# Block 2 stage schedule: y-split prefetch two stages ahead, with score and value steps split and reordered

A Trainium2 kernel in raw Bass, reviewed for correctness before it was run.

## The reference

~~~python
import numpy as np
import jax
import jax.numpy as jnp
def _softmax(x, axis=-1):
    return jax.nn.softmax(x, axis=axis)
def _gelu(x):
    return jax.nn.gelu(x, approximate=True)
def _silu(x):
    return jax.nn.silu(x)
def _sigmoid(x):
    return jax.nn.sigmoid(x)
def _layernorm(x, axis=-1, eps=1e-05):
    m = jnp.mean(x, axis=axis, keepdims=True)
    v = jnp.var(x, axis=axis, keepdims=True)
    return (x - m) / jnp.sqrt(v + eps)
def _scatter_add(tgt, idx, src, axis=0):
    return tgt.at[idx].add(src)
def _segment_sum(src, seg, n):
    return jax.ops.segment_sum(src, seg, n)
kernel_name = 'mk_perceiver_d1_seqx_r4_e076cb'
def setup_inputs(seed: int=0):
    np.random.seed(seed)
    _w = jnp.asarray
    def _rec_inputs():
        import jax
        import jax.numpy as jnp
        _rk = jax.random.key(seed)
        x = 0.002226 + 0.9996 * jax.random.normal(jax.random.fold_in(_rk, 1), (16, 64, 256), jnp.float32)
        _lenS = 64 - jax.random.randint(jax.random.fold_in(_rk, 7), (16,), 0, max(1, 64 // 4) + 1, jnp.int32)
        _lenS2 = 1601 - jax.random.randint(jax.random.fold_in(_rk, 8), (16,), 0, max(1, 1601 // 4) + 1, jnp.int32)
        _ctx_1024P = jax.random.normal(jax.random.fold_in(_rk, 11), (16, 16, 256), jnp.float32)
        _ctx_1024c = jax.random.dirichlet(jax.random.fold_in(_rk, 511), 0.3 * jnp.ones((16,), jnp.float32), (16, 1601))
        _ctx_1024t = jnp.einsum('bsk,bkd->bsd', _ctx_1024c, _ctx_1024P)
        _ctx_1024t = _ctx_1024t * jax.lax.rsqrt(jnp.mean(jnp.square(_ctx_1024t)) + 1e-12) * 0.953939
        ctx_1024 = -0.000125008 + 0.999885 * (_ctx_1024t + 0.3 * jax.random.normal(jax.random.fold_in(_rk, 611), (16, 1601, 256), jnp.float32))
        _validS = jnp.arange(64)[None, :] < _lenS[:, None]
        _validS2 = jnp.arange(1601)[None, :] < _lenS2[:, None]
        _causal = jnp.tril(jnp.ones((64, 64), dtype=bool))
        mask_BxS2_bk0 = jnp.logical_not(jnp.broadcast_to(_validS2[:, :], (16, 1601)))
        return (x, ctx_1024, mask_BxS2_bk0)
    x, ctx_1024, mask_BxS2_bk0 = _rec_inputs()
    def _L0_xattn_setup():
        import jax, jax.numpy as jnp
        import numpy as np
        EPS = 1e-05
        def layer_norm(x, g, b):
            mu = jnp.mean(x, axis=-1, keepdims=True)
            var = jnp.mean((x - mu) ** 2, axis=-1, keepdims=True)
            return (x - mu) * jax.lax.rsqrt(var + EPS) * g + b
        key = jax.random.key(seed)
        ks = jax.random.split(key, 8)
        b, n, l, D = (8, 1024, 64, 256)
        heads, dim_head = (16, 64)
        inner = heads * dim_head
        x = jax.random.normal(ks[0], (b, n, D), dtype=jnp.float32)
        latents = jax.random.normal(ks[1], (b, l, D), dtype=jnp.float32)
        mask = jax.random.randint(ks[2], (b, n), 0, 2) > 0
        Wq = jax.random.normal(ks[3], (D, inner), dtype=jnp.float32) * D ** (-0.5)
        Wkv = jax.random.normal(ks[4], (D, 2 * inner), dtype=jnp.float32) * D ** (-0.5)
        Wout = jax.random.normal(ks[5], (inner, D), dtype=jnp.float32) * inner ** (-0.5)
        g1 = jnp.ones((D,), jnp.float32)
        b1 = jnp.zeros((D,), jnp.float32)
        g2 = jnp.ones((D,), jnp.float32)
        b2 = jnp.zeros((D,), jnp.float32)
        return {'x': x, 'latents': latents, 'mask': mask, 'g1': g1, 'b1': b1, 'g2': g2, 'b2': b2, 'Wq': Wq, 'Wkv': Wkv, 'Wout': Wout}
    _L0_xattn_all = _L0_xattn_setup()
    _L0_xattn_in = {k: v for k, v in _L0_xattn_all.items() if k in ('g1', 'b1', 'g2', 'b2', 'Wq', 'Wkv', 'Wout')}
    del _L0_xattn_all
    def _L0_attn_setup():
        import jax, jax.numpy as jnp
        import numpy as np
        B, T, D = (4, 512, 256)
        N_HEADS = 16
        HEAD_DIM = D // N_HEADS
        def rope(x):
            t, dh = (x.shape[-2], x.shape[-1])
            half = dh // 2
            theta = 1.0 / 10000.0 ** (jnp.arange(half, dtype=jnp.float32) / half)
            ang = jnp.arange(t, dtype=jnp.float32)[:, None] * theta[None, :]
            sin, cos = (jnp.sin(ang), jnp.cos(ang))
            x1 = x[..., 0::2]
            x2 = x[..., 1::2]
            return jnp.concatenate([x1 * cos - x2 * sin, x1 * sin + x2 * cos], axis=-1)
        key = jax.random.key(seed)
        ks = jax.random.split(key, 9)
        s = 0.02
        return {'x': jax.random.normal(ks[0], (B, T, D), dtype=jnp.float32), 'W_q': jax.random.normal(ks[1], (D, D), dtype=jnp.float32) * s, 'b_q': jnp.zeros((D,), dtype=jnp.float32), 'W_k': jax.random.normal(ks[2], (D, D), dtype=jnp.float32) * s, 'b_k': jnp.zeros((D,), dtype=jnp.float32), 'W_v': jax.random.normal(ks[3], (D, D), dtype=jnp.float32) * s, 'b_v': jnp.zeros((D,), dtype=jnp.float32), 'W_o': jax.random.normal(ks[4], (D, D), dtype=jnp.float32) * s, 'b_o': jnp.zeros((D,), dtype=jnp.float32)}
    _L0_attn_all = _L0_attn_setup()
    _L0_attn_in = {k: v for k, v in _L0_attn_all.items() if k in ('W_q', 'b_q', 'W_k', 'b_k', 'W_v', 'b_v', 'W_o', 'b_o')}
    del _L0_attn_all
    def _L0_ffn_setup():
        import jax, jax.numpy as jnp
        import numpy as np
        B, S, D, H, E, K = (4, 512, 256, 1024, 4, 2)
        key = jax.random.key(seed)
        ks = jax.random.split(key, 7)
        s1 = 1.0 / np.sqrt(D)
        s2 = 1.0 / np.sqrt(H)
        return {'x': jax.random.normal(ks[0], (B, S, D), jnp.float32), 'w1': jax.random.uniform(ks[1], (E, D, H), jnp.float32, -s1, s1), 'b1': jax.random.uniform(ks[2], (E, H), jnp.float32, -s1, s1), 'w2': jax.random.uniform(ks[3], (E, H, D), jnp.float32, -s2, s2), 'b2': jax.random.uniform(ks[4], (E, D), jnp.float32, -s2, s2), 'wr': jax.random.uniform(ks[5], (D, E), jnp.float32, -s1, s1), 'br': jax.random.uniform(ks[6], (E,), jnp.float32, -s1, s1)}
    _L0_ffn_all = _L0_ffn_setup()
    _L0_ffn_in = {k: v for k, v in _L0_ffn_all.items() if k in ('w1', 'b1', 'w2', 'b2', 'wr', 'br')}
    del _L0_ffn_all
    return {'x': x, 'ctx_1024': ctx_1024, 'mask_BxS2_bk0': mask_BxS2_bk0, 'L0_xattn_g1': _L0_xattn_in['g1'], 'L0_xattn_b1': _L0_xattn_in['b1'], 'L0_xattn_g2': _L0_xattn_in['g2'], 'L0_xattn_b2': _L0_xattn_in['b2'], 'L0_xattn_Wq': _L0_xattn_in['Wq'], 'L0_xattn_Wkv': _L0_xattn_in['Wkv'], 'L0_xattn_Wout': _L0_xattn_in['Wout'], 'L0_attn_W_q': _L0_attn_in['W_q'], 'L0_attn_b_q': _L0_attn_in['b_q'], 'L0_attn_W_k': _L0_attn_in['W_k'], 'L0_attn_b_k': _L0_attn_in['b_k'], 'L0_attn_W_v': _L0_attn_in['W_v'], 'L0_attn_b_v': _L0_attn_in['b_v'], 'L0_attn_W_o': _L0_attn_in['W_o'], 'L0_attn_b_o': _L0_attn_in['b_o'], 'L0_ffn_w1': _L0_ffn_in['w1'], 'L0_ffn_b1': _L0_ffn_in['b1'], 'L0_ffn_w2': _L0_ffn_in['w2'], 'L0_ffn_b2': _L0_ffn_in['b2'], 'L0_ffn_wr': _L0_ffn_in['wr'], 'L0_ffn_br': _L0_ffn_in['br']}
def reference(x, ctx_1024, mask_BxS2_bk0, L0_xattn_g1, L0_xattn_b1, L0_xattn_g2, L0_xattn_b2, L0_xattn_Wq, L0_xattn_Wkv, L0_xattn_Wout, L0_attn_W_q, L0_attn_b_q, L0_attn_W_k, L0_attn_b_k, L0_attn_W_v, L0_attn_b_v, L0_attn_W_o, L0_attn_b_o, L0_ffn_w1, L0_ffn_b1, L0_ffn_w2, L0_ffn_b2, L0_ffn_wr, L0_ffn_br):
    import jax
    import jax.numpy as jnp
    def _L0_xattn_ref(x, latents, mask, g1, b1, g2, b2, Wq, Wkv, Wout):
        import jax, jax.numpy as jnp
        import numpy as np
        EPS = 1e-05
        def layer_norm(x, g, b):
            mu = jnp.mean(x, axis=-1, keepdims=True)
            var = jnp.mean((x - mu) ** 2, axis=-1, keepdims=True)
            return (x - mu) * jax.lax.rsqrt(var + EPS) * g + b
        heads, dim_head = (16, 64)
        b, n, D = x.shape
        l = latents.shape[1]
        xn = layer_norm(x, g1, b1)
        ln_lat = layer_norm(latents, g2, b2)
        q = ln_lat @ Wq
        kv = jnp.concatenate([xn, ln_lat], axis=1) @ Wkv
        k, v = jnp.split(kv, 2, axis=-1)
        def to_heads(t):
            return t.reshape(t.shape[0], t.shape[1], heads, dim_head).transpose(0, 2, 1, 3)
        q, k, v = (to_heads(q), to_heads(k), to_heads(v))
        scale = 1.0 / np.sqrt(np.sqrt(dim_head)).astype(np.float32)
        weight = jnp.einsum('bhld,bhnd->bhln', q * scale, k * scale)
        full_mask = jnp.concatenate([mask, jnp.ones((b, l), dtype=bool)], axis=1)
        neg = -jnp.finfo(weight.dtype).max
        weight = jnp.where(full_mask[:, None, None, :], weight, neg)
        weight = jax.nn.softmax(weight.astype(jnp.float32), axis=-1).astype(q.dtype)
        out = jnp.einsum('bhln,bhnd->bhld', weight, v)
        out = out.transpose(0, 2, 1, 3).reshape(b, l, heads * dim_head)
        return out @ Wout
    def _L0_attn_ref(x, W_q, b_q, W_k, b_k, W_v, b_v, W_o, b_o):
        import jax, jax.numpy as jnp
        import numpy as np
        B, T, D = (4, 512, 256)
        N_HEADS = 16
        HEAD_DIM = D // N_HEADS
        def rope(x):
            t, dh = (x.shape[-2], x.shape[-1])
            half = dh // 2
            theta = 1.0 / 10000.0 ** (jnp.arange(half, dtype=jnp.float32) / half)
            ang = jnp.arange(t, dtype=jnp.float32)[:, None] * theta[None, :]
            sin, cos = (jnp.sin(ang), jnp.cos(ang))
            x1 = x[..., 0::2]
            x2 = x[..., 1::2]
            return jnp.concatenate([x1 * cos - x2 * sin, x1 * sin + x2 * cos], axis=-1)
        b, t, d = x.shape
        h, dh = (N_HEADS, d // N_HEADS)
        def heads(y):
            return y.reshape(b, t, h, dh).transpose(0, 2, 1, 3)
        q = rope(heads(x @ W_q.T + b_q))
        k = rope(heads(x @ W_k.T + b_k))
        v = heads(x @ W_v.T + b_v)
        scores = jnp.einsum('bhtd,bhsd->bhts', q, k)
        causal = jnp.tril(jnp.ones((t, t), dtype=bool))
        mask = jnp.where(causal, 0.0, -jnp.inf)
        probs = jax.nn.softmax((scores + mask) / jnp.sqrt(jnp.float32(dh)), axis=-1)
        out = jnp.einsum('bhts,bhsd->bhtd', probs, v)
        out = out.transpose(0, 2, 1, 3).reshape(b, t, d)
        return out @ W_o.T + b_o
    def _L0_ffn_ref(x, w1, b1, w2, b2, wr, br):
        import jax, jax.numpy as jnp
        import numpy as np
        B, S, D, H, E, K = (4, 512, 256, 1024, 4, 2)
        Bx, Sx, Dx = x.shape
        xf = x.reshape(-1, Dx)
        logits = xf @ wr + br
        topk_vals, topk_idx = jax.lax.top_k(logits, K)
        gates = jax.nn.softmax(topk_vals, axis=-1)
        h = jax.nn.gelu(jnp.einsum('nd,edh->enh', xf, w1) + b1[:, None, :], approximate=False)
        y = jnp.einsum('enh,ehd->end', h, w2) + b2[:, None, :]
        c = jnp.einsum('eh,ehd->ed', jax.nn.gelu(b1, approximate=False), w2) + b2
        c_sum = c.sum(axis=0)
        yt = jnp.transpose(y, (1, 0, 2))
        y_sel = jnp.take_along_axis(yt, topk_idx[:, :, None], axis=1)
        c_sel = c[topk_idx]
        out = jnp.einsum('nk,nkd->nd', gates, y_sel - c_sel + c_sum[None, None, :])
        return out.reshape(Bx, Sx, Dx)
    x = x + _L0_xattn_ref(ctx_1024, _layernorm(x, axis=-1), mask_BxS2_bk0, L0_xattn_g1, L0_xattn_b1, L0_xattn_g2, L0_xattn_b2, L0_xattn_Wq, L0_xattn_Wkv, L0_xattn_Wout)
    x = x + _L0_attn_ref(_layernorm(x, axis=-1), L0_attn_W_q, L0_attn_b_q, L0_attn_W_k, L0_attn_b_k, L0_attn_W_v, L0_attn_b_v, L0_attn_W_o, L0_attn_b_o)
    x = x + _L0_ffn_ref(_layernorm(x, axis=-1), L0_ffn_w1, L0_ffn_b1, L0_ffn_w2, L0_ffn_b2, L0_ffn_wr, L0_ffn_br)
    return x
_drawn_inputs = setup_inputs
def setup_inputs(seed=0):
    import zlib
    import numpy as np
    out = dict(_drawn_inputs(seed))
    spreads = {'L0_xattn_g1': (1.0, 0.2),
     'L0_xattn_b1': (0.0, 0.1),
     'L0_xattn_g2': (1.0, 0.2),
     'L0_xattn_b2': (0.0, 0.1),
     'L0_attn_b_q': (0.0, 0.8),
     'L0_attn_b_k': (0.0, 2.0),
     'L0_attn_b_v': (0.0, 0.1),
     'L0_attn_b_o': (0.0, 0.1)}
    factors = {'L0_attn_W_q': 8.0, 'L0_attn_W_k': 8.0, 'L0_ffn_b1': 2.884}
    for name, (base, spread) in spreads.items():
        noise = np.random.default_rng([zlib.crc32(name.encode()), seed]).standard_normal(out[name].shape)
        drawn = base * np.exp(spread * noise) if base else spread * noise
        out[name] = jnp.asarray(drawn.astype(out[name].dtype))
    for name, factor in factors.items():
        out[name] = (out[name] * factor).astype(out[name].dtype)
    return out
~~~

## The kernel before

This version passed the check below.

Parts that the change does not touch are left out, as marked.

~~~python
from contextlib import ExitStack
import numpy as np
import concourse.bass as bass
from concourse import mybir
ALU = mybir.AluOpType
ACT = mybir.ActivationFunctionType
AX = mybir.AxisListType
F32 = mybir.dt.float32
F32R = mybir.dt.float32r
BF16 = mybir.dt.bfloat16
U8 = mybir.dt.uint8
P = 128
B, L, D = 16, 64, 256
N = 1601
KD = D // P
HX, DX = 16, 64
PAIRS = HX // 2
INNER = HX * DX
ROWS = B * L
RT = ROWS // P
CH = 13
KEYS = CH * P
LAST = N - 1
CPP = 12
TAIL = CPP * P
QTR = KEYS // 4
NEG = -3.0e38
EPS = 1e-5
GROUPS = [(0, 4), (4, 8), (8, 12), (12, 13)]
STAT = [*range(1, CH + 1), 0]
HL3 = ((0, 0), (0, 1), (1, 0))
X_UNITS = (0, 0, 0, 3, 3, 2, 2, 2, 2, 0, 0, 0, 0)
Y_UNITS = (2, 2, 2, 2, 2, 1, 1, 1, 0, 0, 0, 0, 0)
# ... lines 34 to 104 left out
K_BANK = ((0, 1), (2, 3), (2, 3), (3, 3))
X_FIRST, X_MID, X_END = plan_x(True, False, True), plan_x(True, True, True), plan_x(False, True, False) + [("Y", 1)]
X_LAST = plan_x(True, True, False)
Y_FIRST, Y_MID, Y_LAST = plan_y(False, True), plan_y(True, True), plan_y(True, False)
USE0 = {e: n for n, e in enumerate(t_uses(X_FIRST + Y_FIRST))}
USE = {e: n for n, e in enumerate(t_uses(X_MID + Y_MID))}
NUSE0, NUSE = len(USE0), len(USE)
USE_END = {e: n for n, e in enumerate(t_uses(X_END))}
# ... lines 113 to 153 left out
class Context:
    NPOOL = 25
    def __init__(self, nc, ins, lat_scratch, q_scratch, W, ctx):
        def sb(name, shape, dt):
            return ctx.enter_context(nc.sbuf_tensor(name, shape, dt))
        def sem(name):
            return ctx.enter_context(nc.semaphore(name))
# ... lines 161 to 202 left out
    def q_block_low(self, dve, n, queries):
        W = self.W
# ... lines 205 to 228 left out
    def prepare(self, pool, n):
# ... lines 230 to 261 left out
        link(pool.tensor_tensor(xn0[:, :], raw[:, 13, :], W["g1"][:, :], ALU.mult))
        link(pool.tensor_tensor(xn0[:, :], xn0[:, :], W["b1"][:, :], ALU.add))
        centre(0)
        if n.off > 0:
# ... lines 266 to 275 left out
def block_0(nc, ins, F, W, ctx):
    def sb(name, shape, dt):
        return ctx.enter_context(nc.sbuf_tensor(name, shape, dt))
    def sem(name):
        return ctx.enter_context(nc.semaphore(name))
# ... lines 281 to 286 left out
    g2 = sb("g2", [P, D], F32)
    b2 = sb("b2", [P, D], F32)
    stats = sb("stats0", [P, RT, 6], F32)
    mv = sb("mv", [P, RT, 2], F32)
# ... lines 291 to 295 left out
    bank = [ctx.enter_context(nc.psum_tensor(f"bank0_{n}", [P, 512], F32)) for n in range(4)]
# ... lines 297 to 322 left out
    def _(sp):
        sp.dma_start(x[:, :, :], ins["x"].rearrange("(t p) d -> p t d", p=P)).then_inc(x_in, 16)
        sp.dma_start(g2[:, :], ins["g2"].partition_broadcast(P)).then_inc(g2_in, 16)
        sp.dma_start(b2[:, :], ins["b2x"].partition_broadcast(P)).then_inc(g2_in, 16)
        sp.dma_start(wraw[:, 0, :].rearrange("p (k n) -> p k n", k=KD), ins["wq"].rearrange("(k p) n -> p k n", p=P)
                     ).then_inc(w_in[0], 16)
# ... lines 329 to 331 left out
        sp.dma_start(W["g1"][:, :], ins["g1"].partition_broadcast(P)).then_inc(g1_in, 16)
        sp.dma_start(W["b1"][:, :], ins["b1x"].partition_broadcast(P)).then_inc(g1_in, 16)
        sp.dma_start(F.mask8[:, :], F.mask[0, :].partition_broadcast(P)).then_inc(F.mask_in, 16)
        sp.dma_start(wraw[:, 1, :].rearrange("p (k n) -> p k n", k=PAIRS), ins["wkT"].rearrange("(k p) n -> p k n", p=P)
# ... lines 336 to 376 left out
    def _(dve):
# ... lines 378 to 389 left out
        for t in range(RT):
            dve.wait_ge(scaled, t + 1)
            dve.scalar_tensor_tensor(out=lat[:, t, :], in0=lat[:, t, :], scalar=rboth[:, t:t + 1], in1=b2[:, :],
                                     op0=ALU.mult, op1=ALU.add).then_inc(lat_done, 1)
        for n in range(4):
# ... lines 395 to 455 left out
def block_1(nc, F, y_scratch, shared, ctx):
    W = shared
    def sb(name, shape, dt):
        return ctx.enter_context(nc.sbuf_tensor(name, shape, dt))
    def ps(name):
        return ctx.enter_context(nc.psum_tensor(name, [P, 512], F32))
    def sem(name):
        return ctx.enter_context(nc.semaphore(name))
# ... lines 464 to 707 left out
                        mm = pe.transpose(bank[:, at + (c - a) * P:at + (c - a + 1) * P], raw[:, c, k * P:(k + 1) * P],
                                          ident[:, :])
                    if g == 3:
                        mm = pe.transpose(bank[:, at + P:at + 2 * P], xn0[:, k * P:(k + 1) * P], ident[:, :])
                    if (g, k) == (3, 1):
                        mm.then_inc(k_full, 2)
                    elif g < 3:
                        mm.then_inc(k_full, 1)
                if kind == "A":
                    i, j = e[1:]
                    if j == 0:
                        pe.wait_ge(t_done, b.use(("Q", i)) + 1)
                    if i == 0:
                        wait(pe, k_done, b, 8, 2 * j + 2)
                    wait(pe, score_out, b, 32, 4 * i + j - 3)
                    for k in range(KD):
                        mm = split_pair(pe, s_bank[j][:, 0:QTR], lambda q: qkT[:, i % 2, k, q, :],
                                        lambda q: keyT[:, k, q, j * QTR:(j + 1) * QTR], k == 0, k == KD - 1)
                    mm.then_inc(score_full, 1)
                if kind == "V":
                    h, c = e[1:]
                    slot, _ = value_bank(h, c)
                    if h == 1 and c < 2:
                        pe.wait_ge(t_done, Batch(b.off - 1, b.turn).use(("T", 2, c)) + 1)
                    else:
                        pe.wait_ge(t_done, b.use(("T", h, c)) + 1)
                    if h == 0 and c % 4 == 0:
                        wait(pe, val_done, b, 4, c // 4 + 1)
                    for k in range(KD):
                        if c == 0:
                            wait(pe, out_done, b, 4, k - 1 - 2 * h)
                        mm = split_pair(pe, o_bank[k][:, :], lambda q: val[:, c, q, k * P:(k + 1) * P],
                                        lambda q: probT[:, slot, q, :], c == 0, c == CH - 1)
                    mm.then_inc(pv_done, 1)
        periods(pe, lambda b, x, y: (half(b, x), half(b, y)))
def constants(nc, ctx):
    return {"ident": ctx.enter_context(nc.sbuf_tensor("ident", [P, P], F32)),
            "neghalf": ctx.enter_context(nc.sbuf_tensor("neghalf", [P, 16], F32))}
def shared(nc, ctx):
    def sb(name, shape, dt):
        return ctx.enter_context(nc.sbuf_tensor(name, shape, dt))
    return {
        "g1": sb("g1", [P, D], F32),
        "b1": sb("b1", [P, D], F32),
        "bias": sb("bias", [P, KEYS + 1], BF16),
        "qblk": sb("qblk", [P, PAIRS, 2, P], F32R),
        "wk": sb("wk", [P, PAIRS, 2, D], F32R),
        "wv": sb("wv", [P, KD, 2, INNER], F32R),
    }
def block_2(nc, ins, y_scratch, x2, xn2T, W, ctx):
    def sb(name, shape, dt):
        return ctx.enter_context(nc.sbuf_tensor(name, shape, dt))
    def sem(name):
        return ctx.enter_context(nc.semaphore(name))
    H, DH = 16, D // 16
    yraw = sb("yraw", [P, 2, 2, PAIRS, L], F32)
    ysplit = sb("ysplit", [P, 2, 2, PAIRS, 2, L], F32R)
    xin = sb("xin", [P, RT, D], F32)
    x1 = sb("x1", [P, RT, D], F32)
    xn = sb("xn", [P, 2, D], F32)
    xnT = sb("xnT", [P, 2, 2, KD, 2 * P], F32R)
    wout = sb("wout", [P, PAIRS, 2, D], F32R)
    wqk = sb("wqk", [P, KD, 2, 2 * D], F32R)
    wv = sb("wv_self", [P, KD, 2, D], F32R)
    wo = sb("wo_self", [P, KD, 2, D], F32R)
    wtmp = sb("wtmp", [P, PAIRS * D + 4 * KD * D], F32)
    bqk = sb("bqk", [P, 2 * D], F32)
    bv = sb("bv", [P, D], F32)
    bo = sb("bo", [P, D], F32)
    rot = sb("rot", [P, 2, 8], F32)
    causal = sb("causal", [P, L], F32)
    headmask = sb("headmask", [P, 8], F32)
    vmask = sb("vmask", [P, D], F32)
    qk = sb("qk", [P, 2, 2 * D], F32)
    rc = sb("rc", [P, 2, 2 * D], F32)
    rs = sb("rs", [P, 2, 2 * D], F32)
    rqk = sb("rqk", [P, 2, 2 * D], F32)
    vblk = sb("vblk", [P, 2, 2, D], F32)
    qT = sb("qT", [P, 2, 4, P], F32)
    kblk = sb("kblk", [P, 2, 2, 2, 8, L], F32)
    sc = sb("sc", [P, 2, H, L], F32)
    mx = sb("mx", [P, 2, H], F32)
    sm = sb("sm", [P, 2, H], F32)
    rsm = sb("rsm", [P, 2, H], F32)
    pt = sb("pt", [P, 2, PAIRS, P], F32)
    att = sb("att", [P, 2, D], F32)
    attT = sb("attT", [P, 2, KD, 2, P], F32R)
    xn2 = sb("xn2", [P, 2, D], F32)
    st = sb("st2", [P, 2, 2, 6], F32)
    mv = sb("mv2", [P, 2, 2, 2], F32)
    ve = sb("ve2", [P, 2, 2], F32)
    rstd = sb("rstd2", [P, 2, 2], F32)
    bank = [ctx.enter_context(nc.psum_tensor(f"bank2_{n}", [P, 512], F32)) for n in range(8)]
    w_in = [sem(f"w2_in{n}") for n in range(4)]
    c_in = sem("c2_in")
    x_in = sem("x2_in")
    y_in = [sem(f"y2_in{n}") for n in range(2)]
    wh_done, wol_done, wl_done = sem("w2_high"), sem("wout_low"), sem("w2_low")
    k_first = sem("k_first")
    pool_mask = sem("pool_mask")
    names = ("y_high y_low x1_full x1_done a_stat a_rstd xn_done xnT_full xnT_high xnT_low qk_full v_full qk_biased v_masked "
             "rot_cs rot_done v_done x1b_done r_full qT_done k_done s_full s_max s_exp sum_done p_full p_out pv_full att_done "
             "attT_full attT_high attT_low o_full x2_done d_stat d_rstd xn2_done xn2T_full xn2T_high xn2T_low").split()
    S = {n: sem(n) for n in names}
    own = {n: sem(f"own_{n}") for n in ("dve", "pool")}
    def stages(run):
        for s in range(-1, RT + 4):
            for name, lag in (("d3n", 4), ("a1", 0), ("d3", 4), ("a2n", 0), ("c1", 2), ("d1", 3), ("b1", 1), ("a2", 0),
                              ("d2", 3), ("c2", 2), ("c3", 2), ("b2", 1), ("a0", -1)):
                if 0 <= s - lag < RT:
                    run(name, s - lag)
    def twice(ap):
        return ap.rearrange("p (a l) -> p a l", l=L).unsqueeze(2).to_broadcast([P, 2 * KD, 2, L])
    def doubled(ap):
        return ap.rearrange("p k (b u l) -> p (k b) u l", b=2, u=2)
    def key_blocks(eng, z, t, j, done):
        eng.wait_ge(S["qT_done"], t + 1)
        if t >= 2:
            eng.wait_ge(S["s_full"], t - 1)
        for b in range(2):
            src = qT[:, z, 2 + j, b * L:b * L + L]
            eng.tensor_tensor(kblk[:, z, j, b, :, :], src.unsqueeze(1).to_broadcast([P, 8, L]),
                              headmask[:, :].unsqueeze(2).to_broadcast([P, 8, L]), ALU.mult).then_inc(done, 1)
    def y_low(eng, t):
        eng.wait_ge(S["y_high"], t + 1)
        eng.tensor_tensor(ysplit[:, t % 2, 1, :, :, :], yraw[:, t % 2, :, :, :].rearrange("p b a l -> p a b l"),
                          ysplit[:, t % 2, 0, :, :, :].bitcast(F32), ALU.subtract).then_inc(S["y_low"], 1)
    class Chain:
        def __init__(self, eng, sem_):
            self.eng, self.sem, self.n = eng, sem_, 0
        def __call__(self, ins):
            self.n += 1
            ins.then_inc(self.sem, 1)
            self.eng.wait_ge(self.sem, self.n)
    weights = []
    at = 0
    for name, to, k in (("wout", wout, PAIRS), ("wqk", wqk, KD), ("wvs", wv, KD), ("wos", wo, KD)):
        n = to.shape[-1]
        weights.append((name, wtmp[:, at:at + k * n].rearrange("p (k n) -> p k n", k=k), to))
        at += k * n
    block = ctx.enter_context(nc.Block())
    @block.sync
    def _(sp):
        def load_weight(n):
            name, tmp, _ = weights[n]
            sp.dma_start(tmp, ins[name].rearrange("(k p) n -> p k n", p=P)).then_inc(w_in[n], 16)
        def load_y(rt):
            if rt >= 2:
                sp.wait_ge(S["y_low"], rt - 1)
            sp.dma_start(yraw[:, rt % 2, :, :, :].rearrange("p b a l -> p b (a l)"),
                         y_scratch[2 * rt:2 * rt + 2].rearrange("b p a l -> p b (a l)")).then_inc(y_in[rt % 2], 16)
        load_weight(0)
        load_y(0)
        load_weight(1)
        load_weight(2)
        load_y(1)
        sp.dma_start(xin[:, :, :], ins["x"].rearrange("(t p) d -> p t d", p=P)).then_inc(x_in, 16)
        for to, name in ((bqk, "bqk"), (bv, "bv"), (bo, "bo")):
            sp.dma_start(to[:, :], ins[name].partition_broadcast(P)).then_inc(c_in, 16)
        sp.dma_start(rot[:, :, :], ins["rot"]).then_inc(c_in, 16)
        for to, name in ((causal, "causal"), (headmask, "headmask"), (vmask, "vmask")):
            sp.dma_start(to[:, :], ins[name]).then_inc(c_in, 16)
        load_weight(3)
        for rt in range(2, RT):
            load_y(rt)
    @block.scalar
    def _(act):
        def high_weight(n):
            _, tmp, to = weights[n]
            act.wait_ge(w_in[n], 16)
            act.activation(to[:, :, 0, :], tmp, ACT.Copy).then_inc(wh_done, 1)
        high_weight(0)
        def run(name, t):
            z = t % 2
            if name == "a0":
                act.wait_ge(y_in[z], 16 * (t // 2 + 1))
                if t >= 2:
                    act.wait_ge(S["x1_full"], t - 1)
                act.activation(ysplit[:, z, 0, :, :, :], yraw[:, z, :, :, :].rearrange("p b a l -> p a b l"), ACT.Copy
                               ).then_inc(S["y_high"], 1)
                if t == 0:
                    for n in (1, 2, 3):
                        high_weight(n)
            if name == "a2":
                act.wait_ge(S["xnT_full"], t + 1)
                if t >= 2:
                    act.wait_ge(S["v_full"], t - 1)
                act.activation(doubled(xnT[:, z, 0, :, :]), twice(bank[1][:, 0:D]), ACT.Copy
                               ).then_inc(S["xnT_high"], 1)
            if name == "b2":
                act.wait_ge(S["r_full"], t + 1)
                if t >= 2:
                    act.wait_ge(S["s_full"], t - 1)
                    act.wait_ge(S["k_done"], 2 * t - 2)
                    act.wait_ge(k_first, 2 * t - 2)
                act.activation(qT[:, z, :, :], bank[2][:, :].rearrange("p (k x) -> p k x", k=4), ACT.Copy
                               ).then_inc(S["qT_done"], 1)
            if name == "c1":
                act.wait_ge(S["s_max"], t + 1)
                act.activation(sc[:, z, :, :], sc[:, z, :, :], ACT.Exp, scale=DH ** -0.5).then_inc(S["s_exp"], 1)
            if name == "c2":
                for r in range(2):
                    act.wait_ge(S["p_full"], 2 * t + r + 1)
                    if t >= 2:
                        act.wait_ge(S["pv_full"], t - 1)
                    act.activation(pt[:, z, 4 * r:4 * r + 4, :], bank[(6, 4)[r]][:, :].rearrange("p (a x) -> p a x", a=4),
                                   ACT.Copy).then_inc(S["p_out"], 1)
            if name == "d1":
                act.wait_ge(S["attT_full"], t + 1)
                if t >= 2:
                    act.wait_ge(S["o_full"], t - 1)
                act.activation(attT[:, z, :, 0, :], bank[7][:, 0:D].rearrange("p (k x) -> p k x", k=KD), ACT.Copy
                               ).then_inc(S["attT_high"], 1)
            if name == "d3":
                act.wait_ge(S["xn2T_full"], t + 1)
                act.activation(xn2T[:, :, 0, t * P:(t + 1) * P], bank[7][:, 0:D].rearrange("p (k x) -> p k x", k=KD),
                               ACT.Copy).then_inc(S["xn2T_high"], 1)
        stages(run)
    @block.gpsimd
    def _(pool):
        link = Chain(pool, own["pool"])
        for n in (1, 2, 3):
            _, tmp, to = weights[n]
            pool.wait_ge(wh_done, n + 1)
            pool.tensor_tensor(to[:, :, 1, :], tmp, to[:, :, 0, :].bitcast(F32), ALU.subtract).then_inc(wl_done, 1)
        pool.wait_ge(c_in, 16 * 7)
        pool.tensor_tensor(bv[:, :], bv[:, :], vmask[:, :], ALU.mult).then_inc(pool_mask, 1)
        pool.wait_ge(pool_mask, 1)
        def moments(chain, z, t, stat, done):
            pool.wait_ge(S[stat], t + 1)
            link(pool.tensor_scalar(ve[:, chain, z:z + 1], mv[:, chain, z, 1:2], 1.0, EPS, ALU.mult, ALU.add))
            pool.tensor_tensor(rstd[:, chain, z:z + 1], ve[:, chain, z:z + 1], W["neghalf"][:, 0:1], ALU.pow
                               ).then_inc(S[done], 1)
        def run(name, t):
            z = t % 2
            if name == "a1":
                moments(0, z, t, "a_stat", "a_rstd")
            if name == "b1":
                pool.wait_ge(S["qk_biased"], t + 1)
                if t >= 2:
                    pool.wait_ge(S["r_full"], t - 1)
                cos, sin = (rot[:, n, :].unsqueeze(1).to_broadcast([P, 64, 8]) for n in range(2))
                src = qk[:, z, :].rearrange("p (a i) -> p a i", i=8)
                link(pool.tensor_tensor(rc[:, z, :].rearrange("p (a i) -> p a i", i=8), src, cos, ALU.mult))
                link(pool.tensor_tensor(rs[:, z, :].rearrange("p (a i) -> p a i", i=8), src, sin, ALU.mult))
                c, s, r = (m[:, z, :].rearrange("p (h two i) -> p h two i", two=2, i=8) for m in (rc, rs, rqk))
                pool.tensor_tensor(r[:, :, 0, :], c[:, :, 0, :], s[:, :, 1, :], ALU.subtract).then_inc(S["rot_done"], 1)
                pool.tensor_tensor(r[:, :, 1, :], s[:, :, 0, :], c[:, :, 1, :], ALU.add).then_inc(S["rot_done"], 1)
                pool.wait_ge(S["v_masked"], t + 1)
                pool.tensor_tensor(vblk[:, z, :, :], vblk[:, z, :, :], bv[:, :].unsqueeze(1).to_broadcast([P, 2, D]), ALU.add
                                   ).then_inc(S["v_done"], 1)
                pool.wait_ge(S["xn_done"], t + 1)
                pool.tensor_tensor(x1[:, t, :], x1[:, t, :], bo[:, :], ALU.add).then_inc(S["x1b_done"], 1)
            if name == "d2":
                moments(1, z, t, "d_stat", "d_rstd")
            if name == "b2":
                key_blocks(pool, z, t, 1, S["k_done"])
            if name == "a0" and t > 0:
                y_low(pool, t)
        stages(run)
    @block.vector
    def _(dve):
        link = Chain(dve, own["dve"])
        _, tmp, to = weights[0]
        dve.wait_ge(wh_done, 1)
        dve.tensor_tensor(to[:, :, 1, :], tmp, to[:, :, 0, :].bitcast(F32), ALU.subtract).then_inc(wol_done, 1)
        y_low(dve, 0)
        dve.wait_ge(c_in, 16 * 7)
        dve.wait_ge(x_in, 16)
        def low(to, src, high, done):
            dve.tensor_tensor(to, src, high.bitcast(F32), ALU.subtract).then_inc(S[done], 1)
        def run(name, t):
            z = t % 2
            if name == "a1":
                dve.wait_ge(S["x1_full"], t + 1)
                dve.tensor_tensor(x1[:, t, :], bank[0][:, 0:D], xin[:, t, :], ALU.add).then_inc(S["x1_done"], 1)
                dve.wait_ge(S["x1_done"], t + 1)
                link(dve.bn_stats(st[:, 0, z, :], x1[:, t, :]))
                dve.bn_aggr(mv[:, 0, z, :], st[:, 0, z, :]).then_inc(S["a_stat"], 1)
            if name == "a2n":
                dve.wait_ge(S["a_rstd"], t + 1)
                if t >= 2:
                    dve.wait_ge(S["xnT_full"], t - 1)
                dve.tensor_scalar(xn[:, z, :], x1[:, t, :], mv[:, 0, z, 0:1], rstd[:, 0, z:z + 1], ALU.subtract, ALU.mult
                                  ).then_inc(S["xn_done"], 1)
            if name == "a2":
                dve.wait_ge(S["xnT_high"], t + 1)
                low(doubled(xnT[:, z, 1, :, :]), twice(bank[1][:, 0:D]), doubled(xnT[:, z, 0, :, :]), "xnT_low")
            if name == "b1":
                dve.wait_ge(S["qk_full"], t + 1)
                if t >= 2:
                    dve.wait_ge(S["rot_done"], 2 * t - 2)
                dve.tensor_tensor(qk[:, z, :], bank[2][:, :], bqk[:, :], ALU.add).then_inc(S["qk_biased"], 1)
                dve.wait_ge(S["v_full"], t + 1)
                if t >= 2:
                    dve.wait_ge(S["pv_full"], t - 1)
                dve.tensor_tensor(vblk[:, z, :, :], bank[3][:, :].rearrange("p (b d) -> p b d", b=2),
                                  vmask[:, :].unsqueeze(1).to_broadcast([P, 2, D]), ALU.mult).then_inc(S["v_masked"], 1)
            if name == "b2":
                key_blocks(dve, z, t, 0, k_first)
            if name == "c1":
                dve.wait_ge(S["s_full"], t + 1)
                for j in range(2):
                    link(dve.tensor_tensor(sc[:, z, 8 * j:8 * j + 8, :], bank[4 + j][:, :].rearrange("p (h s) -> p h s", h=8),
                                           causal[:, :].unsqueeze(1).to_broadcast([P, 8, L]), ALU.add))
                link(dve.tensor_reduce(mx[:, z, :], sc[:, z, :, :], AX.X, ALU.max))
                dve.tensor_tensor(sc[:, z, :, :], sc[:, z, :, :], mx[:, z, :].unsqueeze(2).to_broadcast([P, H, L]),
                                  ALU.subtract).then_inc(S["s_max"], 1)
            if name == "c2":
                dve.wait_ge(S["s_exp"], t + 1)
                link(dve.tensor_reduce(sm[:, z, :], sc[:, z, :, :], AX.X, ALU.add))
                dve.reciprocal(rsm[:, z, :], sm[:, z, :]).then_inc(S["sum_done"], 1)
            if name == "c3":
                dve.wait_ge(S["sum_done"], t + 1)
                dve.wait_ge(S["pv_full"], t + 1)
                if t >= 2:
                    dve.wait_ge(S["attT_full"], t - 1)
                dve.tensor_tensor(att[:, z, :].rearrange("p (h i) -> p h i", h=H), bank[5][:, 0:D].rearrange("p (h i) -> p h i", h=H),
                                  rsm[:, z, :].unsqueeze(2).to_broadcast([P, H, DH]), ALU.mult).then_inc(S["att_done"], 1)
            if name == "d1":
                dve.wait_ge(S["attT_high"], t + 1)
                low(attT[:, z, :, 1, :], bank[7][:, 0:D].rearrange("p (k x) -> p k x", k=KD), attT[:, z, :, 0, :], "attT_low")
            if name == "d2":
                dve.wait_ge(S["o_full"], t + 1)
                dve.wait_ge(S["x1b_done"], t + 1)
                dve.tensor_tensor(x2[:, t, :], bank[7][:, 0:D], x1[:, t, :], ALU.add).then_inc(S["x2_done"], 1)
                dve.wait_ge(S["x2_done"], t + 1)
                link(dve.bn_stats(st[:, 1, z, :], x2[:, t, :]))
                dve.bn_aggr(mv[:, 1, z, :], st[:, 1, z, :]).then_inc(S["d_stat"], 1)
            if name == "d3n":
                dve.wait_ge(S["d_rstd"], t + 1)
                if t >= 2:
                    dve.wait_ge(S["xn2T_full"], t - 1)
                dve.tensor_scalar(xn2[:, z, :], x2[:, t, :], mv[:, 1, z, 0:1], rstd[:, 1, z:z + 1], ALU.subtract, ALU.mult
                                  ).then_inc(S["xn2_done"], 1)
            if name == "d3":
                dve.wait_ge(S["xn2T_high"], t + 1)
                low(xn2T[:, :, 1, t * P:(t + 1) * P], bank[7][:, 0:D].rearrange("p (k x) -> p k x", k=KD),
                    xn2T[:, :, 0, t * P:(t + 1) * P], "xn2T_low")
        stages(run)
    @block.tensor
    def _(pe):
        ident = W["ident"]
        def run(name, t):
            z = t % 2
            if name == "a1":
                pe.wait_ge(wol_done, 1)
                pe.wait_ge(S["y_low"], t + 1)
                if t >= 1:
                    pe.wait_ge(S["x1_done"], t)
                for a in range(PAIRS):
                    mm = split_pair(pe, bank[0][:, 0:D], lambda q: ysplit[:, z, q, a, :, :].rearrange("p b l -> p (b l)"),
                                    lambda q: wout[:, a, q, :], a == 0, a == PAIRS - 1)
                mm.then_inc(S["x1_full"], 1)
            if name == "a2":
                pe.wait_ge(S["xn_done"], t + 1)
                if t >= 1:
                    pe.wait_ge(S["xnT_low"], t)
                for k in range(KD):
                    mm = pe.transpose(bank[1][:, k * P:(k + 1) * P], xn[:, z, k * P:(k + 1) * P], ident[:, :])
                mm.then_inc(S["xnT_full"], 1)
            if name == "b1":
                pe.wait_ge(S["xnT_low"], t + 1)
                pe.wait_ge(wl_done, 2)
                if t >= 1:
                    pe.wait_ge(S["qT_done"], t)
                for k in range(KD):
                    mm = split_pair(pe, bank[2][:, :], lambda q: xnT[:, z, q, k, L:L + P], lambda q: wqk[:, k, q, :],
                                    k == 0, k == KD - 1)
                mm.then_inc(S["qk_full"], 1)
                if t >= 1:
                    pe.wait_ge(S["v_masked"], t)
                for b in range(2):
                    for k in range(KD):
                        mm = split_pair(pe, bank[3][:, b * D:(b + 1) * D],
                                        lambda q: xnT[:, z, q, k, b * P:(b + 1) * P],
                                        lambda q: wv[:, k, q, :], k == 0, k == KD - 1)
                mm.then_inc(S["v_full"], 1)
            if name == "b2":
                pe.wait_ge(S["rot_done"], 2 * t + 2)
                pe.wait_ge(S["qk_biased"], t + 1)
                for n in range(4):
                    mm = pe.transpose(bank[2][:, n * P:(n + 1) * P], rqk[:, z, n * P:(n + 1) * P], ident[:, :])
                mm.then_inc(S["r_full"], 1)
            if name == "c1":
                pe.wait_ge(k_first, 2 * t + 2)
                pe.wait_ge(S["k_done"], 2 * t + 2)
                if t >= 1:
                    pe.wait_ge(S["p_out"], 2 * t)
                    pe.wait_ge(S["att_done"], t)
                for j in range(2):
                    for b in range(2):
                        mm = pe.matmul(bank[4 + j][b * L:(b + 1) * L, :], qT[:, z, j, b * L:(b + 1) * L],
                                       kblk[:, z, j, b, :, :].rearrange("p h s -> p (h s)"), start=True, stop=True)
                mm.then_inc(S["s_full"], 1)
            if name == "c2":
                pe.wait_ge(S["s_exp"], t + 1)
                if t >= 1:
                    pe.wait_ge(S["p_out"], 2 * t - 1)
                for r in range(2):
                    for a in range(4):
                        hh = 8 * r + 2 * a
                        mm = pe.transpose(bank[(6, 4)[r]][:, a * P:(a + 1) * P],
                                          sc[:, z, hh:hh + 2, :].rearrange("p h s -> p (h s)"), ident[:, :])
                    mm.then_inc(S["p_full"], 1)
            if name == "c3":
                pe.wait_ge(S["p_out"], 2 * t + 2)
                pe.wait_ge(S["v_done"], t + 1)
                for b in range(2):
                    for a in range(PAIRS):
                        mm = pe.matmul(bank[5][b * L:(b + 1) * L, a * 32:(a + 1) * 32], pt[:, z, a, b * L:(b + 1) * L],
                                       vblk[:, z, b, a * 32:(a + 1) * 32], start=True, stop=True)
                mm.then_inc(S["pv_full"], 1)
            if name == "d1":
                pe.wait_ge(S["att_done"], t + 1)
                if t >= 1:
# ... lines 1124 to 1126 left out
                mm.then_inc(S["attT_full"], 1)
            if name == "d2":
                pe.wait_ge(S["attT_low"], t + 1)
                pe.wait_ge(wl_done, 3)
# ... lines 1131 to 1133 left out
                mm.then_inc(S["o_full"], 1)
            if name == "d3":
                pe.wait_ge(S["xn2_done"], t + 1)
                for k in range(KD):
# ... lines 1138 to 1141 left out
HT = HID // P
def block_3(nc, ins, out, x2, xn2T, ctx):
    def sb(name, shape, dt):
        return ctx.enter_context(nc.sbuf_tensor(name, shape, dt))
    def sem(name):
        return ctx.enter_context(nc.semaphore(name))
# ... lines 1148 to 1150 left out
    w2 = sb("w2", [P, HT, 2, D], F32R)
    b1 = sb("b1e", [P, 2, HT], F32)
    b2 = sb("b2e", [P, E4, D], F32)
    gb = sb("gb", [P, HT], F32)
    gbs = sb("gbs", [P, 2, HT, P], F32R)
# ... lines 1156 to 1170 left out
    hbank = [ctx.enter_context(nc.psum_tensor(f"hbank{n}", [P, 512], F32)) for n in range(3)]
    ybank = [ctx.enter_context(nc.psum_tensor(f"ybank{n}", [P, 512], F32)) for n in range(3)]
    rbank = ctx.enter_context(nc.psum_tensor("rbank", [P, 512], F32))
# ... lines 1174 to 1201 left out
    def _(sp):
# ... lines 1203 to 1205 left out
        def load_w2(n):
# ... lines 1207 to 1209 left out
            wait(sp, gb_done, n, 1, 0)
            sp.dma_start(b1[:, 0, :], ins["b1"][n.lin(1, 0)]).then_inc(b1_in, 16)
        sp.dma_start(wrraw[:, :, :], ins["wr"].rearrange("(k p) n -> p k n", p=P)).then_inc(r_in, 16)
        sp.dma_start(br[:, :], ins["br"].partition_broadcast(P)).then_inc(r_in, 16)
        load_w1(Batch(0))
        load_w2(Batch(0))
        sp.dma_start(b2[:, :, :].rearrange("p e d -> p (e d)"), ins["b2e"].partition_broadcast(P)).then_inc(b2_in, 16)
        def body(e, more):
            if more:
# ... lines 1219 to 1227 left out
    def _(act):
# ... lines 1229 to 1237 left out
        def body(e, more):
            wait(act, b1_in, e, 16, 16)
            act.activation(gb[:, :], b1[:, 0, :], ACT.Gelu).then_inc(gb_done, 1)
            wait(act, w2_in, e, 16, 16)
            wait(act, y_full, e, 9, 0)
            wait(act, gb_done, e, 1, 1)
            act.activation(gbs[:, 0, :, :], gb[:, :].unsqueeze(2).to_broadcast([P, HT, P]), ACT.Copy).then_inc(gb_high, 1)
            for m in range(2 * HT):
# ... lines 1246 to 1249 left out
                wait(act, h_done, e, 16, m - 1)
                act.activation(hid[:, z, :], hbank[z][:, :], ACT.Gelu, bias=b1[:, 0, t:t + 1]).then_inc(h_gelu, 1)
                wait(act, h_gelu, e, 16, m + 1)
                act.activation(hT[:, t, 0, s], hid[:, z, :], ACT.Copy).then_inc(h_high, 1)
# ... lines 1254 to 1259 left out
    def _(dve):
# ... lines 1261 to 1289 left out
        dve.wait_ge(b2_in, 16)
        link(dve.tensor_tensor(b2[:, 0, :], b2[:, 0, :], b2[:, 1, :], ALU.add))
        link(dve.tensor_tensor(b2[:, 2, :], b2[:, 2, :], b2[:, 3, :], ALU.add))
        dve.tensor_tensor(csum[:, :], b2[:, 0, :], b2[:, 2, :], ALU.add).then_inc(c_add, 1)
        split_w1(Batch(0))
        def body(e, more):
# ... lines 1296 to 1361 left out
def build(nc, ins, out, lat_scratch, q_scratch, y_scratch):
    with ExitStack() as ctx:
        W = constants(nc, ctx)
        with ExitStack() as cross:
            X = W | shared(nc, cross)
            F = Context(nc, ins, lat_scratch, q_scratch, X, cross)
# ... lines 1368 to 1371 left out
        with ExitStack() as kept:
            x2 = kept.enter_context(nc.sbuf_tensor("x2", [P, RT, D], F32))
            xn2T = kept.enter_context(nc.sbuf_tensor("xn2T", [P, KD, 2, ROWS], F32R))
# ... lines 1375 to 1378 left out
def kernel(**inputs):
# ... lines 1380 to 1393 left out
    arrays = {
# ... lines 1395 to 1400 left out
        "bv": flat("L0_attn_b_v"), "bo": flat("L0_attn_b_o"),
        "w1": flat("L0_ffn_w1"), "w2": flat("L0_ffn_w2"), "b1": lay(flat("L0_ffn_b1").reshape(E4, HT, P).transpose(0, 2, 1)),
        "b2e": lay(flat("L0_ffn_b2").reshape(-1)), "wr": flat("L0_ffn_wr"), "br": flat("L0_ffn_br"),
        "rot": lay(np.stack([np.cos(angle), np.sin(angle)], 1).astype(np.float32)),
# ... lines 1405 to 1410 left out
    for name, a in arrays.items():
        in_map[f"in_{name}"] = a
        ins[name] = nc.dram_tensor(f"in_{name}", a.shape, mybir.dt.from_np(a.dtype), kind="ExternalInput").ap()
    out = nc.dram_tensor("out", (ROWS, D), F32, kind="ExternalOutput").ap()
    lat_scratch = nc.dram_tensor("lat_scratch", (B, L, D), F32, kind="Internal").ap()
    q_scratch = nc.dram_tensor("q_scratch", (B, P, PAIRS, L), F32, kind="Internal").ap()
    y_scratch = nc.dram_tensor("y_scratch", (B, P, PAIRS, L), F32, kind="Internal").ap()
# ... lines 1418 to 1421 left out
~~~

## The change

The change retunes the software pipeline of the self-attention block. The split of y into high and low parts (`a0`) moves from one stage ahead to two, so that the output projection of a row tile finds its operands ready. On the Vector engine the score step is cut into a causal add (`c1`) and a max/subtract (`c1m`), and the value masking becomes `b1v`, so that other short steps fit between them. `b2` now precedes `c3`, so that the rotated transposes start while the probabilities are still being copied out.

~~~diff
--- before.py
+++ after.py
@@ -810,11 +810,11 @@
              "attT_full attT_high attT_low o_full x2_done d_stat d_rstd xn2_done xn2T_full xn2T_high xn2T_low").split()
     S = {n: sem(n) for n in names}
     own = {n: sem(f"own_{n}") for n in ("dve", "pool")}
     def stages(run):
-        for s in range(-1, RT + 4):
-            for name, lag in (("d3n", 4), ("a1", 0), ("d3", 4), ("a2n", 0), ("c1", 2), ("d1", 3), ("b1", 1), ("a2", 0),
-                              ("d2", 3), ("c2", 2), ("c3", 2), ("b2", 1), ("a0", -1)):
+        for s in range(-2, RT + 4):
+            for name, lag in (("d3n", 4), ("a1", 0), ("d3", 4), ("a2n", 0), ("c1", 2), ("d1", 3), ("b1", 1), ("c1m", 2),
+                              ("a2", 0), ("d2", 3), ("b1v", 1), ("c2", 2), ("b2", 1), ("c3", 2), ("a0", -2)):
                 if 0 <= s - lag < RT:
                     run(name, s - lag)
     def twice(ap):
         return ap.rearrange("p (a l) -> p a l", l=L).unsqueeze(2).to_broadcast([P, 2 * KD, 2, L])
@@ -901,9 +901,9 @@
                     act.wait_ge(S["k_done"], 2 * t - 2)
                     act.wait_ge(k_first, 2 * t - 2)
                 act.activation(qT[:, z, :, :], bank[2][:, :].rearrange("p (k x) -> p k x", k=4), ACT.Copy
                                ).then_inc(S["qT_done"], 1)
-            if name == "c1":
+            if name == "c1m":
                 act.wait_ge(S["s_max"], t + 1)
                 act.activation(sc[:, z, :, :], sc[:, z, :, :], ACT.Exp, scale=DH ** -0.5).then_inc(S["s_exp"], 1)
             if name == "c2":
                 for r in range(2):
@@ -997,8 +997,9 @@
                 dve.wait_ge(S["qk_full"], t + 1)
                 if t >= 2:
                     dve.wait_ge(S["rot_done"], 2 * t - 2)
                 dve.tensor_tensor(qk[:, z, :], bank[2][:, :], bqk[:, :], ALU.add).then_inc(S["qk_biased"], 1)
+            if name == "b1v":
                 dve.wait_ge(S["v_full"], t + 1)
                 if t >= 2:
                     dve.wait_ge(S["pv_full"], t - 1)
                 dve.tensor_tensor(vblk[:, z, :, :], bank[3][:, :].rearrange("p (b d) -> p b d", b=2),
@@ -1009,8 +1010,9 @@
                 dve.wait_ge(S["s_full"], t + 1)
                 for j in range(2):
                     link(dve.tensor_tensor(sc[:, z, 8 * j:8 * j + 8, :], bank[4 + j][:, :].rearrange("p (h s) -> p h s", h=8),
                                            causal[:, :].unsqueeze(1).to_broadcast([P, 8, L]), ALU.add))
+            if name == "c1m":
                 link(dve.tensor_reduce(mx[:, z, :], sc[:, z, :, :], AX.X, ALU.max))
                 dve.tensor_tensor(sc[:, z, :, :], sc[:, z, :, :], mx[:, z, :].unsqueeze(2).to_broadcast([P, H, L]),
                                   ALU.subtract).then_inc(S["s_max"], 1)
             if name == "c2":
~~~

## The check

The check is the build for the chip, then a run in the instruction-level simulator with its race detector on. The run must end, and the outputs must be finite and agree with the reference within bounds. The ways it can end:

A. it passes
B. a data race: two accesses to the same memory (SBUF, PSUM or DRAM) that nothing orders, a PSUM bank conflict among them
C. a semaphore race: a wait that different increments can meet, or an increment or clear that is not ordered with a wait and can change what the wait sees
D. deadlock or hang: instructions wait on each other for ever, whether the build finds the cycle, the simulator stops, or the run times out
E. NaN or inf turns up in an output or on the way
F. wrong values: finite, but they differ from the reference by more than the check allows
G. a read of memory that was never written or still holds another tile's data, or an access out of bounds
H. the build refuses the kernel: no space, an operand or instruction that the hardware rules do not allow, or a check of the builder such as low-precision accumulation
I. the chip stops the program with an error

## The review, before the run

**y path, the part whose distance changed.** `a0` now has lag -2, so t=0 runs at s=-2, t=1 at s=-1, and t=2 at the end of s=0.

- ACT's `wait_ge(S["x1_full"], t - 1)` asks for `a1(t-2)`, which stands earlier in the same stage. The two slots of `ysplit` still suffice and no cycle arises.
- `load_y(rt)` waits for `y_low >= rt - 1`, which is meant to say that `y_low(rt-2)` has finished reading `yraw`.

**Who increments `y_low`.** There are two writers: DVE for t=0 (`y_low(dve, 0)`) and Pool for t>0 (`if name == "a0" and t > 0: y_low(pool, t)`).

Before the change, Pool reached t=1 at the end of s=0. By then it had run `a1(0)`, whose `moments` waits for `a_stat >= 1`. That needs `x1_full`, which needs PE's `a1(0)`, which waits for `y_low >= 1`. At that point the only possible increment was DVE's, so the chain ordered DVE first and Pool second.

Now Pool runs `y_low(pool, 1)` at s=-1, before `a1(0)`. Its path up to there is:

- `wh_done` 2, 3 and 4, all from ACT;
- `c_in >= 112`, from DMA;
- its own `pool_mask`;
- `y_high >= 2`, from ACT.

ACT's path to `y_high = 2` waits only for `w_in[0..3]`, `y_in[0]` and `y_in[1]`. `load_y(0)` and `load_y(1)` carry no wait. DVE appears nowhere on this path.

DVE's own path to its first increment is `wh_done >= 1`, the `wout` low part, then `y_high >= 1`. Pool's increment for t=1 and DVE's increment for t=0 are therefore unordered.

**Which waits this exposes.**

- PE's `a1(0)`: `pe.wait_ge(S["y_low"], t + 1)` with value 1 can be met by Pool's increment. `wol_done` covers only the preceding DVE instruction, not `y_low(0)`. PE could then read `ysplit[:, 0, 1]` while DVE writes it.
- SP's `load_y(2)`: the wait for `y_low >= 1` can likewise be met by Pool. The DMA would then overwrite `yraw[:, 0]` while DVE reads it.

In likely timing DVE comes first, since Pool has three weight subtractions ahead of it, so the values may well be right. Timing is no ordering, though: the Trainium skill's architecture page says that engines run in parallel and synchronise only through semaphores. The code elsewhere keeps separate counters per engine (`k_first`/`k_done`, `wol_done`/`wl_done`). From t=2 on, Pool's increments follow `a_stat(0)` and are ordered after DVE's.

**Checked and found safe.**

- `c1`/`c1m`: both `link` calls in `c1` wait before other DVE steps run, and `own["dve"]` counts only chained steps, so the max reads finished scores. ACT's Exp moved to `c1m` and still waits for `s_max`.
- `sc` reuse: `s_full(t)` follows `p_out >= 2t`, so the transposes of t-2 have ended.
- `b1v`: `v_full` comes from PE's `b1`, whose waits (`xnT_low`, `wl_done`, `qT_done`, `v_masked >= t`) need only earlier stages or weight preparation. Bank 3 and `vblk` keep their waits.
- Pool `b1` waits for `v_masked`, now behind DVE's `d2(s-3)`. That needs `x1b_done` from an earlier stage of Pool's, so there is no cycle.
- ACT's `d1` now precedes Exp. It needs `att_done(s-3)` from the previous stage and `xn2T_low` at most from DVE's earlier `d3`.
- `b2` before `c3`: DVE's key blocks need `qT_done`, then `r_full`, and PE issues those transposes before `c3`. PE's `c3` needs `p_out` from ACT's `c2`, which precedes ACT's `b2`.
- Banks 4 and 5: `c1(t)` waits for `p_out >= 2t` and `att_done >= t`; both are from the previous stage. Banks 1, 2 and 7 keep their handshakes.
- Stages run from s=-2 to 11, so every step covers t=0..7. Arithmetic, shapes and allocations are unchanged.

The place that deserves the least trust is the shared `y_low` counter at t=0 and t=1.

Chances: A 8%, B 6%, C 82%, D 2%, E 0.5%, F 0.5%, G 0.5%, H 0.3%, I 0.2%.

Forecast: C.

## The result

The version failed with a semaphore race.

~~~text
SemaphoreRace: Pool (I-6440) increments semaphore 173:y_low from 1 to 2 and is not ordered after SP (I-6231)'s wait for it >= 1, which can be met by DVE (I-6646) (incremented it to 1) and also by this update: on hardware the wait may pass after either.
~~~

## The repair

A later version passed the same check. Against the failing version:

~~~diff
--- before.py
+++ after.py
@@ -797,18 +797,19 @@
     mv = sb("mv2", [P, 2, 2, 2], F32)
     ve = sb("ve2", [P, 2, 2], F32)
     rstd = sb("rstd2", [P, 2, 2], F32)
     bank = [ctx.enter_context(nc.psum_tensor(f"bank2_{n}", [P, 512], F32)) for n in range(8)]
     w_in = [sem(f"w2_in{n}") for n in range(4)]
     c_in = sem("c2_in")
     x_in = sem("x2_in")
     y_in = [sem(f"y2_in{n}") for n in range(2)]
     wh_done, wol_done, wl_done = sem("w2_high"), sem("wout_low"), sem("w2_low")
+    y0_low = sem("y0_low")
     k_first = sem("k_first")
     pool_mask = sem("pool_mask")
     names = ("y_high y_low x1_full x1_done a_stat a_rstd xn_done xnT_full xnT_high xnT_low qk_full v_full qk_biased v_masked "
              "rot_cs rot_done v_done x1b_done r_full qT_done k_done s_full s_max s_exp sum_done p_full p_out pv_full att_done "
              "attT_full attT_high attT_low o_full x2_done d_stat d_rstd xn2_done xn2T_full xn2T_high xn2T_low").split()
     S = {n: sem(n) for n in names}
     own = {n: sem(f"own_{n}") for n in ("dve", "pool")}
     def stages(run):
         for s in range(-2, RT + 4):
@@ -825,19 +826,25 @@
         if t >= 2:
             eng.wait_ge(S["s_full"], t - 1)
         for b in range(2):
             src = qT[:, z, 2 + j, b * L:b * L + L]
             eng.tensor_tensor(kblk[:, z, j, b, :, :], src.unsqueeze(1).to_broadcast([P, 8, L]),
                               headmask[:, :].unsqueeze(2).to_broadcast([P, 8, L]), ALU.mult).then_inc(done, 1)
     def y_low(eng, t):
         eng.wait_ge(S["y_high"], t + 1)
         eng.tensor_tensor(ysplit[:, t % 2, 1, :, :, :], yraw[:, t % 2, :, :, :].rearrange("p b a l -> p a b l"),
-                          ysplit[:, t % 2, 0, :, :, :].bitcast(F32), ALU.subtract).then_inc(S["y_low"], 1)
+                          ysplit[:, t % 2, 0, :, :, :].bitcast(F32), ALU.subtract
+                          ).then_inc(y0_low if t == 0 else S["y_low"], 1)
+    def wait_y_low(eng, t):
+        if t == 0:
+            eng.wait_ge(y0_low, 1)
+        else:
+            eng.wait_ge(S["y_low"], t)
     class Chain:
         def __init__(self, eng, sem_):
             self.eng, self.sem, self.n = eng, sem_, 0
         def __call__(self, ins):
             self.n += 1
             ins.then_inc(self.sem, 1)
             self.eng.wait_ge(self.sem, self.n)
     weights = []
     at = 0
@@ -847,19 +854,19 @@
         at += k * n
     block = ctx.enter_context(nc.Block())
     @block.sync
     def _(sp):
         def load_weight(n):
             name, tmp, _ = weights[n]
             sp.dma_start(tmp, ins[name].rearrange("(k p) n -> p k n", p=P)).then_inc(w_in[n], 16)
         def load_y(rt):
             if rt >= 2:
-                sp.wait_ge(S["y_low"], rt - 1)
+                wait_y_low(sp, rt - 2)
             sp.dma_start(yraw[:, rt % 2, :, :, :].rearrange("p b a l -> p b (a l)"),
                          y_scratch[2 * rt:2 * rt + 2].rearrange("b p a l -> p b (a l)")).then_inc(y_in[rt % 2], 16)
         load_weight(0)
         load_y(0)
         load_weight(1)
         load_weight(2)
         load_y(1)
         sp.dma_start(xin[:, :, :], ins["x"].rearrange("(t p) d -> p t d", p=P)).then_inc(x_in, 16)
         for to, name in ((bqk, "bqk"), (bv, "bv"), (bo, "bo")):
@@ -1048,19 +1055,19 @@
                     xn2T[:, :, 0, t * P:(t + 1) * P], "xn2T_low")
         stages(run)
     @block.tensor
     def _(pe):
         ident = W["ident"]
         def run(name, t):
             z = t % 2
             if name == "a1":
                 pe.wait_ge(wol_done, 1)
-                pe.wait_ge(S["y_low"], t + 1)
+                wait_y_low(pe, t)
                 if t >= 1:
                     pe.wait_ge(S["x1_done"], t)
                 for a in range(PAIRS):
                     mm = split_pair(pe, bank[0][:, 0:D], lambda q: ysplit[:, z, q, a, :, :].rearrange("p b l -> p (b l)"),
                                     lambda q: wout[:, a, q, :], a == 0, a == PAIRS - 1)
                 mm.then_inc(S["x1_full"], 1)
             if name == "a2":
                 pe.wait_ge(S["xn_done"], t + 1)
                 if t >= 1:
~~~

## Which parts matter

Each of these was run through the same check:

- only the part of the repair at lines 806 to 806 (from `k_first = sem("k_first")`) of the failing version: failed with a semaphore race, as before
- the repair without its part at lines 856 to 856 (from `sp.wait_ge(S["y_low"], rt - 1)`) of the failing version: failed with a data race ("RaceCondition: Single-core race (core 0) / WRITE(yraw) without proper synchronization with prior op READ(yraw) which is DVE instruction #2696, but this WRITE is only synchronized with DVE instructions through #2694. The current op is SDMA packets on HWDGE queue of SP (qSPDynamicHW) engines 0,1,2,3,4,5,6,7,8,9,10,11,12,13,14,15 (#186 on engine 0). / Prior Instruction I-6646 : DVE TensorTensor wait:S[y_high]>=1 out=[dt.float32r@ysplit_set+1024:[[4096, 128], [1, 1024]]] in=[dt.float32@yraw_set:[[2048, 128], [64, 8], [512, 2], [1, 64]], dt.float32@ysplit_set")
- the repair without its part at lines 1057 to 1057 (from `pe.wait_ge(S["y_low"], t + 1)`) of the failing version: failed with a data race ("RaceCondition: Single-core race (core 0) / READ(ysplit) without proper synchronization with prior op WRITE(ysplit) which is DVE instruction #2696, but this READ is only synchronized with DVE instructions through #2695. / Prior Instruction I-6646 : DVE TensorTensor wait:S[y_high]>=1 out=[dt.float32r@ysplit_set+1024:[[4096, 128], [1, 1024]]] in=[dt.float32@yraw_set:[[2048, 128], [64, 8], [512, 2], [1, 64]], dt.float32@ysplit_set:[[4096, 128], [1, 1024]]] op=AluOpType.subtract  update:S[y0_low]++1")

## Why

**The fault.** `S["y_low"]` has two writers. DVE does t=0 in `y_low(dve, 0)`. Pool does every t above 0 in `if name == "a0" and t > 0: y_low(pool, t)`. One counter with two writers is sound, for a wait that either one's increment could meet, only while the increments are ordered. The change from `("a0", -1)` to `("a0", -2)`, with `range(-2, RT + 4)`, removed that order for the first two.

Before the change, Pool reached `a0` with t=1 at the end of s=0, after its own `a1(0)`. That step waits for `a_stat >= 1`. DVE gives `a_stat` after `y_low(dve, 0)` in its own stream, so DVE's increment preceded Pool's first.

After the change, Pool reaches t=1 at s=-1, where every other stage has t below 0 and is skipped. Pool's waits up to there are:

- `wh_done` up to 4;
- `c_in` at 112;
- its own `pool_mask`;
- `y_high >= 2`.

ACT, the DMAs and Pool itself meet all of these. DVE meets none, so the two increments have no order.

**The message.** In the simulated run DVE moved `y_low` from 0 to 1. Pool's update from 1 to 2 is then its first, t=1. SP's wait for `>= 1` is `load_y(2)`, where `rt - 1` is 1. Pool's update could have met that wait as well. SP could then load new data into `yraw` slot 0 while DVE still reads it.

PE's `a1(0)` waited for the same value: `pe.wait_ge(S["y_low"], t + 1)`. The message does not name it, but it is exposed in the same way.

**The repair.** `.then_inc(y0_low if t == 0 else S["y_low"], 1)` gives DVE its own semaphore and leaves `y_low` to Pool alone. `wait_y_low` then waits for `y0_low >= 1` at t=0, and for `y_low >= t` otherwise. That fits, because y_low(t) is Pool's t-th increment. SP calls it with `rt - 2` and PE with `t`, so each wait names the producer whose work it needs.

This is a cure. The runs of parts show that the order itself matters:

- Declaring `y0_low` alone leaves the same semaphore race.
- With SP's old wait kept, `load_y(2)` waits on Pool. The check reports a WRITE to `yraw` unordered with DVE's earlier READ.
- With PE's old wait kept, `a1(0)` waits on Pool. The check reports a READ of `ysplit` unordered with DVE's WRITE. By count, PE would also wait at t=7 for 8 of Pool's 7 increments; the race is what was reported, and that hang was not run to.

So, in this repair, both rewritten waits are needed along with the split counter. The prior instruction in both data races, I-6646, waits for `y_high >= 1` on DVE and writes the low half of `ysplit`. That is `y_low(dve, 0)`.

**Left as it was.** The repair leaves `c1m`, `b1v`, `b2` before `c3` and the new distance of `a0` as they are, and that version passes. The new prefetch distance exposed the shared counter, and it passes the check once the counters are split.

**Not settled.** Putting only `a0` back to lag -1 was not run. Leaving out the changed `then_inc` or the helper on its own was not run. No run shows Pool finishing before DVE.

## On a chip

It could do harm on a chip: if Pool's subtraction for t=1 finished before DVE's for t=0, SP could overwrite `yraw` under DVE's read, or PE could use an unfinished low half of `ysplit`, and nothing in the code would report the wrong numbers. This rests on the code and on the skill's architecture page, by which engines run in parallel and are ordered only through semaphores. In the simulated run DVE came first, and nothing shown tells how often a chip would reverse that.

## The review in hindsight

The review was right, in letter, semaphore and place. The deciding step was to ask who increments `y_low` and then to list every wait on Pool's path to its first increment, ending with "DVE appears nowhere on this path."

It also recovered the order the old schedule had supplied, through `a_stat`. That explains why a shared counter that had passed stopped being safe.

It named two exposed waits, PE's `a1(0)` and SP's `load_y(2)`. The tool named only SP's, and the runs of parts confirm that both had to change. Its remark that `wol_done` covers only the preceding DVE instruction fits the later report, where PE's read is synchronized through #2695 and the write is #2696. It judged that DVE would probably come first and rightly did not take that as an ordering.

## What to carry to other kernels

When a software pipeline stage moves earlier, list every semaphore that stage increments and check whether another engine increments it too. If so, find the chain of waits that ordered the two increments and see whether it survives the move. Where it does not, give each producer its own semaphore and rewrite every wait on the old one: here, keeping either old wait turned the semaphore race into a data race.
